# Late gate projections in the last attention group: their steps, their PSUM bank and the waits around the first FFN tile

A Trainium2 kernel in raw Bass, reviewed for correctness before it was run.

## The reference

~~~python
import numpy as np
import jax
import jax.numpy as jnp
def _softmax(x, axis=-1):
    return jax.nn.softmax(x, axis=axis)
def _gelu(x):
    return jax.nn.gelu(x, approximate=True)
def _silu(x):
    return jax.nn.silu(x)
def _sigmoid(x):
    return jax.nn.sigmoid(x)
def _layernorm(x, axis=-1, eps=1e-05):
    m = jnp.mean(x, axis=axis, keepdims=True)
    v = jnp.var(x, axis=axis, keepdims=True)
    return (x - m) / jnp.sqrt(v + eps)
def _scatter_add(tgt, idx, src, axis=0):
    return tgt.at[idx].add(src)
def _segment_sum(src, seg, n):
    return jax.ops.segment_sum(src, seg, n)
kernel_name = 'mk_flamingo_gated_d1_seqx_r4_eae122'
def setup_inputs(seed: int=0):
    np.random.seed(seed)
    _w = jnp.asarray
    def _rec_inputs():
        import jax
        import jax.numpy as jnp
        _rk = jax.random.key(seed)
        x = -0.000125 + 0.9999 * jax.random.normal(jax.random.fold_in(_rk, 1), (16, 100, 512), jnp.float32)
        _lenS = 100 - jax.random.randint(jax.random.fold_in(_rk, 7), (16,), 0, max(1, 100 // 4) + 1, jnp.int32)
        _lenS2 = 361 - jax.random.randint(jax.random.fold_in(_rk, 8), (16,), 0, max(1, 361 // 4) + 1, jnp.int32)
        _ctx_2048P = jax.random.normal(jax.random.fold_in(_rk, 11), (16, 16, 512), jnp.float32)
        _ctx_2048c = jax.random.dirichlet(jax.random.fold_in(_rk, 511), 0.3 * jnp.ones((16,), jnp.float32), (16, 361))
        _ctx_2048t = jnp.einsum('bsk,bkd->bsd', _ctx_2048c, _ctx_2048P)
        _ctx_2048t = _ctx_2048t * jax.lax.rsqrt(jnp.mean(jnp.square(_ctx_2048t)) + 1e-12) * 0.953939
        ctx_2048 = -0.000514642 + 1.00011 * (_ctx_2048t + 0.3 * jax.random.normal(jax.random.fold_in(_rk, 611), (16, 361, 512), jnp.float32))
        _validS = jnp.arange(100)[None, :] < _lenS[:, None]
        _validS2 = jnp.arange(361)[None, :] < _lenS2[:, None]
        _causal = jnp.tril(jnp.ones((100, 100), dtype=bool))
        mask_BxS2_bk0 = jnp.logical_not(jnp.broadcast_to(_validS2[:, :], (16, 361)))
        _g = jax.random.normal(jax.random.fold_in(_rk, 9001), (2, 1), jnp.float32)
        _g = jnp.sign(_g) * jnp.maximum(jnp.abs(_g), 1.0) + (_g == 0) * 1.0
        g_xattn = _g[0]
        g_ffn = _g[1]
        return (x, ctx_2048, mask_BxS2_bk0, g_xattn, g_ffn)
    x, ctx_2048, mask_BxS2_bk0, g_xattn, g_ffn = _rec_inputs()
    def _L0_xattn_setup():
        import jax, jax.numpy as jnp
        import numpy as np
        H = 512
        NH = 16
        HD = H // NH
        EPS = 1e-06
        def rmsnorm(x, w, eps=EPS):
            var = jnp.mean(x * x, axis=-1, keepdims=True)
            return x * jax.lax.rsqrt(var + eps) * w
        key = jax.random.key(seed)
        ks = jax.random.split(key, 9)
        B, L, M = (4, 1024, 64)
        s = 1.0 / np.sqrt(H)
        return {'hidden_states': jax.random.normal(ks[0], (B, L, H), dtype=jnp.float32), 'memory_tokens': jax.random.normal(ks[1], (B, M, H), dtype=jnp.float32), 'memory_mask': jax.random.randint(ks[2], (B, M), 0, 2).astype(bool), 'norm_w': jnp.ones((H,), dtype=jnp.float32), 'wq': jax.random.normal(ks[3], (H, H), dtype=jnp.float32) * s, 'wk': jax.random.normal(ks[4], (H, H), dtype=jnp.float32) * s, 'wv': jax.random.normal(ks[5], (H, H), dtype=jnp.float32) * s, 'wo': jax.random.normal(ks[6], (H, H), dtype=jnp.float32) * s, 'wg': jax.random.normal(ks[7], (H, H), dtype=jnp.float32) * s}
    _L0_xattn_all = _L0_xattn_setup()
    _L0_xattn_in = {k: v for k, v in _L0_xattn_all.items() if k in ('norm_w', 'wq', 'wk', 'wv', 'wo', 'wg')}
    del _L0_xattn_all
    def _L0_ffn_setup():
        import jax, jax.numpy as jnp
        import numpy as np
        _FP4_LUT = jnp.array([0.0, 0.5, 1.0, 1.5, 2.0, 3.0, 4.0, 6.0, -0.0, -0.5, -1.0, -1.5, -2.0, -3.0, -4.0, -6.0], dtype=jnp.float32)
        GROUP_SIZE = 128
        EPS = 1e-06
        def _dequant_fp4(packed_i32, scales_f16, group_size):
            out_f, in_p = packed_i32.shape
            w = packed_i32.astype(jnp.uint32)
            shifts = jnp.arange(8, dtype=jnp.uint32) * 4
            nib = w[:, :, None] >> shifts & jnp.uint32(15)
            vals = _FP4_LUT[nib.astype(jnp.int32)].reshape(out_f, in_p * 8)
            s = scales_f16.astype(jnp.float32).T
            s_full = jnp.repeat(s, group_size, axis=1)
            return vals * s_full
        key = jax.random.key(seed)
        k1, k2, k3, k4, k5 = jax.random.split(key, 5)
        B, S, H, I = (4, 512, 512, 1408)
        x = jax.random.normal(k1, (B, S, H), dtype=jnp.float32)
        gate_up_packed = jax.random.randint(k2, (2 * I, H // 8), 0, 2147483647, dtype=jnp.int32)
        gate_up_scales = jax.random.uniform(k3, (H // GROUP_SIZE, 2 * I), dtype=jnp.float32).astype(jnp.float16)
        down_packed = jax.random.randint(k4, (H, I // 8), 0, 2147483647, dtype=jnp.int32)
        down_scales = jax.random.uniform(k5, (I // GROUP_SIZE, H), dtype=jnp.float32).astype(jnp.float16)
        return {'x': x, 'gate_up_packed': gate_up_packed, 'gate_up_scales': gate_up_scales, 'down_packed': down_packed, 'down_scales': down_scales}
    _L0_ffn_all = _L0_ffn_setup()
    _L0_ffn_in = {k: v for k, v in _L0_ffn_all.items() if k in ('gate_up_packed', 'gate_up_scales', 'down_packed', 'down_scales')}
    del _L0_ffn_all
    return {'x': x, 'ctx_2048': ctx_2048, 'mask_BxS2_bk0': mask_BxS2_bk0, 'g_xattn': g_xattn, 'g_ffn': g_ffn, 'L0_xattn_norm_w': _L0_xattn_in['norm_w'], 'L0_xattn_wq': _L0_xattn_in['wq'], 'L0_xattn_wk': _L0_xattn_in['wk'], 'L0_xattn_wv': _L0_xattn_in['wv'], 'L0_xattn_wo': _L0_xattn_in['wo'], 'L0_xattn_wg': _L0_xattn_in['wg'], 'L0_ffn_gate_up_packed': _L0_ffn_in['gate_up_packed'], 'L0_ffn_gate_up_scales': _L0_ffn_in['gate_up_scales'], 'L0_ffn_down_packed': _L0_ffn_in['down_packed'], 'L0_ffn_down_scales': _L0_ffn_in['down_scales']}
def reference(x, ctx_2048, mask_BxS2_bk0, g_xattn, g_ffn, L0_xattn_norm_w, L0_xattn_wq, L0_xattn_wk, L0_xattn_wv, L0_xattn_wo, L0_xattn_wg, L0_ffn_gate_up_packed, L0_ffn_gate_up_scales, L0_ffn_down_packed, L0_ffn_down_scales):
    import jax
    import jax.numpy as jnp
    def _L0_xattn_ref(hidden_states, memory_tokens, memory_mask, norm_w, wq, wk, wv, wo, wg):
        import jax, jax.numpy as jnp
        import numpy as np
        H = 512
        NH = 16
        HD = H // NH
        EPS = 1e-06
        def rmsnorm(x, w, eps=EPS):
            var = jnp.mean(x * x, axis=-1, keepdims=True)
            return x * jax.lax.rsqrt(var + eps) * w
        B, L, C = hidden_states.shape
        M = memory_tokens.shape[1]
        scale = HD ** (-0.5)
        x = rmsnorm(hidden_states, norm_w)
        q = (x @ wq.T).reshape(B, L, NH, HD)
        k = (memory_tokens @ wk.T).reshape(B, M, NH, HD)
        v = (memory_tokens @ wv.T).reshape(B, M, NH, HD)
        attn = jnp.einsum('blhd,bmhd->bhlm', q, k) * scale
        attn = jnp.where(memory_mask[:, None, None, :], attn, -jnp.inf)
        attn = jax.nn.softmax(attn, axis=-1)
        attn = jnp.nan_to_num(attn, nan=0.0)
        out = jnp.einsum('bhlm,bmhd->blhd', attn, v).reshape(B, L, C)
        out = out @ wo.T
        gate = jax.nn.sigmoid(x @ wg.T)
        return gate * out
    def _L0_ffn_ref(x, gate_up_packed, gate_up_scales, down_packed, down_scales):
        import jax, jax.numpy as jnp
        import numpy as np
        _FP4_LUT = jnp.array([0.0, 0.5, 1.0, 1.5, 2.0, 3.0, 4.0, 6.0, -0.0, -0.5, -1.0, -1.5, -2.0, -3.0, -4.0, -6.0], dtype=jnp.float32)
        GROUP_SIZE = 128
        EPS = 1e-06
        def _dequant_fp4(packed_i32, scales_f16, group_size):
            out_f, in_p = packed_i32.shape
            w = packed_i32.astype(jnp.uint32)
            shifts = jnp.arange(8, dtype=jnp.uint32) * 4
            nib = w[:, :, None] >> shifts & jnp.uint32(15)
            vals = _FP4_LUT[nib.astype(jnp.int32)].reshape(out_f, in_p * 8)
            s = scales_f16.astype(jnp.float32).T
            s_full = jnp.repeat(s, group_size, axis=1)
            return vals * s_full
        I = gate_up_packed.shape[0] // 2
        w_gu = _dequant_fp4(gate_up_packed, gate_up_scales, GROUP_SIZE)
        w_down = _dequant_fp4(down_packed, down_scales, GROUP_SIZE)
        gate_up = jnp.einsum('bsh,oh->bso', x, w_gu)
        gate, up = (gate_up[..., :I], gate_up[..., I:])
        h = jax.nn.silu(gate) * up
        y = jnp.einsum('bsi,hi->bsh', h, w_down)
        rms = jnp.sqrt(jnp.mean(y * y, axis=-1, keepdims=True) + EPS)
        return y / rms
    x = x + jnp.tanh(g_xattn[0]) * _L0_xattn_ref(_layernorm(x, axis=-1), ctx_2048, mask_BxS2_bk0, L0_xattn_norm_w, L0_xattn_wq, L0_xattn_wk, L0_xattn_wv, L0_xattn_wo, L0_xattn_wg)
    x = x + jnp.tanh(g_ffn[0]) * _L0_ffn_ref(_layernorm(x, axis=-1), L0_ffn_gate_up_packed, L0_ffn_gate_up_scales, L0_ffn_down_packed, L0_ffn_down_scales)
    return x
_drawn_inputs = setup_inputs
def setup_inputs(seed=0):
    import zlib
    import numpy as np
    out = dict(_drawn_inputs(seed))
    spreads = {'L0_xattn_norm_w': (1.0, 0.2)}
    factors = {}
    for name, (base, spread) in spreads.items():
        noise = np.random.default_rng([zlib.crc32(name.encode()), seed]).standard_normal(out[name].shape)
        drawn = base * np.exp(spread * noise) if base else spread * noise
        out[name] = jnp.asarray(drawn.astype(out[name].dtype))
    for name, factor in factors.items():
        out[name] = (out[name] * factor).astype(out[name].dtype)
    return out
~~~

## The kernel before

This version passed the check below.

Parts that the change does not touch are left out, as marked.

~~~python
from contextlib import ExitStack
import numpy as np
import concourse.bass as bass
from concourse import mybir
F32, F32R, BF16, F16 = mybir.dt.float32, mybir.dt.float32r, mybir.dt.bfloat16, mybir.dt.float16
I32, I16, U8 = mybir.dt.int32, mybir.dt.int16, mybir.dt.uint8
ALU = mybir.AluOpType
ACT = mybir.ActivationFunctionType
AXIS_X = mybir.AxisListType.X
B, L, D = 16, 100, 512
M = 361
HEADS, HD = 16, 32
KT = D // 128
NB = 4
GROUPS = B // NB
GT = NB * L
HG = 4
HPG = HEADS // HG
TAIL = 96
KC = NB * TAIL
CHUNK = 128
CHUNKS = KC // CHUNK
STEPS = HEADS
SEGMENTS = (((0, 96, 0), (96, 32, 1)), ((0, 64, 0), (64, 64, 1)), ((0, 32, 0), (32, 32, 1), (64, 64, 1)))
VW = HD + 2
HALF = D // 2
VALUES_SET = 2 + sum(len(rows) for rows in SEGMENTS)
FF = 1408
FT = FF // 128
TOKENS = B * L
TG = 320
FGROUPS = TOKENS // TG
ROWS = (128, 128, 64)
OTILES = tuple(min(128, TOKENS - n) for n in range(0, TOKENS, 128))
RING = 2 * TG
TILES_BESIDE = [[n for n, rows in enumerate(OTILES) if TG * (j - 1) < 128 * n + rows <= TG * j] for j in range(FGROUPS + 1)]
FP4_UNIT = 16384.0
MASKED = 1e30
KINDS = "uduudu"
PIECES = len(KINDS) * (GROUPS - 1)
UP_PIECES, DOWN_PIECES = KINDS.count("u") * (GROUPS - 1), KINDS.count("d") * (GROUPS - 1)
LEFT = [sum(1 if k == "u" else 2 for k in KINDS[:q]) for q in range(len(KINDS) + 1)]
LN_EPS, RMS_EPS = 1e-5, 1e-6
def build(nc, x, ctx_tail, ctx_full, mask, mask_tail, g_xattn, g_ffn, norm_w, wq, wk, wv, wo, wg,
          packed, gu_scales, dn_scales, identity, shifts, x1_dram, gu_dram, dn_dram, out):
    es = ExitStack()
    with es:
        def sem(name):
            return es.enter_context(nc.semaphore(name))
        def sb(stack, name, shape, dt):
            return stack.enter_context(nc.sbuf_tensor(name, shape, dt))
# ... lines 52 to 76 left out
        FIRST, OTHERS = slice(0, 128), slice(128, D)
# ... lines 78 to 150 left out
        bank = [es.enter_context(nc.psum_tensor(f"bank{i}", [128, 512], F32)) for i in range(8)]
        SC, PT, PV = bank[2:6], bank[6], bank[7]
        FLAGS = bank[7]
# ... lines 154 to 174 left out
        s_xa = [sem(f"residual_loaded{s}") for s in range(2)]
        s_pj, s_pjhi, s_pjlo = sem("projected"), sem("projection_hi"), sem("projection_lo")
        s_g, s_o = sem("gate_projected"), sem("out_projected")
        s_sc, s_max, s_exp = sem("scores_ready"), sem("max_ready"), sem("exp_done")
        s_pt, s_pthi, s_ptlo = sem("probsT_ready"), sem("probsT_hi"), sem("probsT_lo")
        s_pv, s_inv, s_on = sem("attn_ready"), sem("inverse_ready"), sem("attn_normed")
        s_pvlow, s_pvsum = sem("attn_low_copied"), sem("attn_summed")
        s_gate, s_gated, s_x1 = sem("gate_ready"), sem("gated_ready"), sem("x1_ready")
        f_load, f_ctxhi, f_ctx, f_bias = sem("full_loaded"), sem("full_ctx_hi"), sem("full_ctx_split"), sem("full_bias")
        f_ln, f_pow, f_xn = sem("full_ln_chain"), sem("full_rstd"), sem("full_xn_ready")
# ... lines 185 to 200 left out
        s_bln, s_bpow, s_mn = sem("ffn_ln_chain"), sem("ffn_rstd"), sem("mn_ready")
        s_mt, s_mthi, s_mtlo = sem("mT_ready"), sem("mT_hi"), sem("mT_lo")
        s_gu, s_ea, s_ed = sem("gate_up_ready"), sem("group_scaled_act"), sem("group_scaled_dve")
        s_gate_sum, s_up_sum = sem("gate_summed"), sem("up_summed")
# ... lines 205 to 208 left out
        HI, LO = 0, 1
# ... lines 210 to 212 left out
        STATS_AT, NORMED_AT, TURNED_AT = 6, {7: 0, 8: 1, 9: 2}, {8: 0, 9: 1, 10: 2}
        FIRST_AT = {11: 0, 12: 1, 13: 2, 14: 3, 15: 4}
        AT_LAST = ("H", 5, "T3", 6, "O0", "O1", 7, "O2", "O3", 8, 9, 10)
        STATS_BESIDE, NORM_BESIDE, TURN_BESIDE = (0, 1, 2), (3, 4, 5), (5, 7, 9)
# ... lines 217 to 231 left out
            return bank[PRODUCT_BANK[FT * j + t, KT * i + k]]
        def ring(first, count):
            return slice(first % RING, first % RING + count)
        def chunks_beside(j, t):
            chunks = [(n, c) for n in TILES_BESIDE[j] for c in range(FT)]
            per = len(TILES_BESIDE[j])
            return chunks[per * t:per * t + per]
        def tiles_done(j, t):
            if t == 0:
                j, t = j - 1, FT
            return [n for n, c in chunks_beside(j, t - 1) if c == FT - 1] if j > 0 else []
        def phase_barrier(engine):
            engine.sem_inc(s_pa, 1)
            engine.wait_ge(s_pa, 5)
        PASSES = ((HI, HI), (HI, LO), (LO, HI))
        def product(out_ap, lhs, rhs, tiles):
            last = None
            for t in range(tiles):
                for p, (a, b) in enumerate(PASSES):
                    last = nc.tensor.matmul(out_ap, lhs(a, t), rhs(b, t), start=t == 0 and p == 0,
                                            stop=t == tiles - 1 and p == 2)
            return last
        def product_lo_last(out_ap, lhs, rhs, tiles, wait_hi, wait_lo):
            wait_hi()
            for t in range(tiles):
                for p, a in enumerate((HI, LO)):
                    nc.tensor.matmul(out_ap, lhs(a, t), rhs(HI, t), start=t == 0 and p == 0, stop=False)
            last = None
            for t in range(tiles):
                wait_lo(t)
                last = nc.tensor.matmul(out_ap, lhs(HI, t), rhs(LO, t), start=False, stop=t == tiles - 1)
            return last
        HEAD = ["X0", "X1", "X2", "X3", "Q0", "K0"]
        BESIDE = {0: ["Q1", "B0"], 1: ["K1", "T3", "B1"], 2: ["O0"], 3: ["O1", "B2"], 4: ["Q2", "O2"], 5: ["O3", "K2", "T0"],
                  6: ["G0"], 7: ["Q3", "G1"], 8: ["K3", "X0"], 9: ["T1", "G2", "X1"], 10: ["G3", "X2"], 11: ["X3", "K0"],
                  12: ["Q0"], 13: ["T2", "A0"], 14: ["A1"], 15: ["A2"]}
        LOOP_FROM, AHEAD, SCORES_AT = 6, 2, 2
        IN_STEPS = []
        for i in range(LOOP_FROM, LOOP_FROM + STEPS):
            IN_STEPS += ([f"S{(i // HPG + 1) % HG}"] if i % HPG == SCORES_AT else []) + BESIDE[i % STEPS]
        USERS = IN_STEPS[IN_STEPS.index("X0"):] + IN_STEPS[:IN_STEPS.index("X0")]
        OF_LAST = [n for n in USERS if n[0] in "GTO" and n not in IN_STEPS[:IN_STEPS.index("X0")] and n != "T0"]
        OF_LAST += [n for n in ("S2", "S3") if n not in IN_STEPS[:IN_STEPS.index("X0")]]
        CYCLE = [n for n in USERS if n[0] != "S"]
        SPLIT_JOBS = [n for n in CYCLE if n[0] in "XQKABT"]
        NORM_AT = {6: (0, 1), 7: (2, 3)}
        CTX_AT = {9: (0, 1), 10: (2, 3)}
        MASK_AT = 11
        STAGES = [(q, stage) for q in range(len(KINDS)) for stage in range(5 if KINDS[q] == "d" else 4)]
        DECODE_AT = {((LOOP_FROM + n // 2) % STEPS, 1): STAGES[n:n + 2] for n in range(0, len(STAGES), 2)}
        CONTEXT_AT = 13
        FIRST_CYCLE = HEAD + [n for n in CYCLE if n not in OF_LAST and n not in HEAD]
        LAST_CYCLE = [n for n in CYCLE if n in OF_LAST]
        SPLIT_OF_LAST = sum(n[0] == "T" for n in OF_LAST)
        def order(c):
            return {0: FIRST_CYCLE, GROUPS: LAST_CYCLE}.get(c, CYCLE) if isinstance(c, int) else CYCLE
        BANK_OF = dict(G0=0, Q3=2, G1=1, K3=0, X0=3, T1=2, G2=1, X1=0, G3=1, X2=0, X3=2, K0=1, Q0=0, T2=2, A0=1, A1=0, A2=2,
                       Q1=1, B0=3, K1=0, T3=2, B1=3, O0=1, O1=0, B2=2, Q2=1, O2=0, O3=1, K2=0, T0=1)
        BANK_OF_FIRST = {**BANK_OF, **dict(X0=3, X1=0, X2=4, X3=2, A0=0, A1=1, A2=0)}
        BANK_OF_THIRD = {**BANK_OF, **dict(G0=0, G1=1, Q3=2, K3=0)}
        BANK_OF_LAST = {**BANK_OF, **dict(T1=2, G2=0, G3=0, T2=1, T3=1, O0=1, O1=5, O2=1, O3=5)}
        def users(c):
            if not isinstance(c, int) or 0 < c < GROUPS:
                return USERS
            if c == GROUPS:
                return [n for n in USERS if n in OF_LAST]
            return HEAD + ["S0"] + [n for n in USERS if n not in OF_LAST and n not in HEAD and n != "S0"]
        def bank_of(c, name):
            return ({0: BANK_OF_FIRST, GROUPS - 1: BANK_OF_THIRD, GROUPS: BANK_OF_LAST}.get(c, BANK_OF) if isinstance(c, int) else BANK_OF)[name]
        def job_bank(c, name):
            return bank[bank_of(c, name)]
        def split_count(c, name):
            if isinstance(c, int) and c in (0, GROUPS):
                before = len(SPLIT_JOBS) * c - SPLIT_OF_LAST if c else 0
                return before + [n for n in order(c) if n in SPLIT_JOBS].index(name) + 1
            return len(SPLIT_JOBS) * c - SPLIT_OF_LAST + SPLIT_JOBS.index(name) + 1
        def owner(c, name):
            return c - 1 if name in OF_LAST else c
        def exists(c, name):
            return not isinstance(c, int) or (1 <= c if name in OF_LAST else 0 <= c < GROUPS)
        def before_in_bank(c, name, number):
            while True:
                at = users(c).index(name) if name else len(users(c))
                for other in reversed(users(c)[:at]):
                    if number in range(2, 6) if other[0] == "S" else bank_of(c, other) == number:
                        return c, other
                c, name = c - 1, None
                if isinstance(c, int) and c < 0:
                    return None
        def beside(g, i):
            jobs = [(g + (i >= LOOP_FROM and IN_STEPS.index(n) >= IN_STEPS.index("X0")), n) for n in BESIDE[i]]
            return [job for job in jobs if exists(*job)]
        def step_ahead(g, i):
            g, i = (g, i + AHEAD) if i + AHEAD < STEPS else (g + 1, i + AHEAD - STEPS)
            return [(g, i)] if not isinstance(g, int) or g < GROUPS else []
        def scores_at(g, i):
            if i % HPG != SCORES_AT:
                return []
            g, hg = (g, i // HPG + 1) if i // HPG + 1 < HG else (g + 1, 0)
            return [(g, hg)] if not isinstance(g, int) or g < GROUPS else []
        def last_step(g, i):
            return (g, i - 1) if i else (g - 1, STEPS - 1)
        def value_cols(name, vh, rows, blk):
            c, half = int(name[1]), "AB".index(name[0])
            cols = slice(HPG * 2 * VW * half, HPG * 2 * VW * (half + 1))
            return vb[vh][rows, c, blk, cols].rearrange("p (h w) -> p h w", w=VW)[:, :, 0:HD]
        def tails_do(engine):
            engine.wait_ge(s_setup, SETUP)
            return engine.value_load(tailsdo[0:1, 0:1], min_val=0, max_val=1)
        FULL_JOBS = [f"V{c}" for c in range(CHUNKS)] + ["X"] + [f"{k}{hg}" for hg in range(HG) for k in "KQT"]
        def full_count(b, name):
            return len(FULL_JOBS) * b + FULL_JOBS.index(name) + 1
        SETUP = 8
        PV_LOW = 256
        FJ, FO = bank[0], bank[1]
        @block.sync
        def _(sp):
            sp.dma_start(gates[:, 0:1], g_xattn.unsqueeze(0).broadcast_to([128, 1])).then_inc(s_gates, 16)
            sp.dma_start(gates[:, 1:2], g_ffn.unsqueeze(0).broadcast_to([128, 1])).then_inc(s_gates, 16)
            sp.dma_start(maskall[:, :], mask).then_inc(s_mask, 16)
            for b in range(NB):
                sp.dma_start(xn[:, b, :], x[b]).then_inc(s_x[b], 16)
            sp.dma_start(ident[:, :], identity).then_inc(s_ident, 16)
            sp.dma_start(normw[:, :], norm_w).then_inc(s_normw, 16)
            def load_weight(name, w):
                sp.dma_start(raw[name][:, :, :], w.rearrange("(k p) n -> p k n", p=128)).then_inc(s_w[name], 16)
            def load_tail_mask(g):
# ... lines 359 to 374 left out
            def load_tokens(g, b):
                sp.wait_ge(s_pj, split_count(g, f"X{b}"))
                sp.dma_start(xn[:, b, :], x[bass.ds(NB * (g + 1) + b, 1)].rearrange("o t d -> (o t) d")).then_inc(s_x[b], 16)
            def load_context(g):
# ... lines 379 to 447 left out
            def cycle(g, last=False):
                for i in range(LOOP_FROM, LOOP_FROM + STEPS):
                    i %= STEPS
                    for place in range(3):
                        for unit in DECODE_AT.get((i, place), ()):
                            behind_decoding(g, *unit, last)
                    for name in BESIDE[i]:
                        if name[0] == "X" and not last:
                            load_tokens(g + 1, int(name[1]))
# ... lines 457 to 460 left out
                    elif i == CONTEXT_AT:
                        sp.wait_ge(s_pj, split_count(GROUPS - 1, "X3"))
                        for b in range(NB):
                            sp.wait_ge(s_x1st[b], 32)
# ... lines 465 to 486 left out
            with sp.If(tails_do(sp)):
# ... lines 488 to 496 left out
                all_kept()
                sp.wait_ge(s_pj, split_count(GROUPS - 1, "B2"))
                load_gate_up(range(0, 4))
                sp.wait_ge(s_pj, split_count(GROUPS - 1, "Q3"))
                load_gate_up(range(4, 5))
                sp.wait_ge(s_pj, split_count(GROUPS - 1, "K3"))
                load_gate_up(range(5, FT))
                load_down(range(0, 1))
# ... lines 505 to 522 left out
            with sp.Else():
                sp.wait_ge(s_pjlo, len(HEAD))
                sp.wait_ge(s_mb, 1)
                full_loads(0)
# ... lines 527 to 546 left out
        def _(pool):
            nc.gpsimd.memset(halfpow[:, :], -0.5).then_inc(s_pconst, 1)
            nc.gpsimd.memset(ones[:, :], 1.0).then_inc(s_pconst, 1)
            def mask_bias(g):
                wait_apart(pool, s_mraw, 16 * (g + 1))
                if not isinstance(g, int) or g:
                    wait_apart(pool, s_sc, STEPS * g)
                nc.gpsimd.tensor_scalar(mb[:, :], mraw[:, :], 1.0, MASKED, ALU.subtract, ALU.mult).then_inc(s_mb, 1)
# ... lines 555 to 569 left out
            def step(g, i, last=False):
                if not isinstance(g, int) or g or i:
                    attn_norm(*last_step(g, i))
                if last and i == STATS_AT:
# ... lines 574 to 651 left out
            with pool.If(tails_do(pool)):
                for i in range(LOOP_FROM):
                    step(0, i)
                    if i < KT:
                        weight_lo("wo", i)
                with pool.Fori(0, GROUPS - 1) as g:
                    for i in range(LOOP_FROM, STEPS):
                        step(g, i)
                    for i in range(LOOP_FROM):
                        step(g + 1, i)
                for i in range(LOOP_FROM, STEPS):
                    step(GROUPS - 1, i, True)
                for part_of in AT_LAST:
                    if part_of == "H":
                        attn_norm(GROUPS - 1, STEPS - 1)
                    elif isinstance(part_of, int):
                        ffn_tile(0, part_of)
                rest()
# ... lines 670 to 682 left out
        def _(act):
# ... lines 684 to 691 left out
            def ctx_hi(g, k):
                if k == 0:
                    act.wait_ge(s_ctx, 16 * (g + 1))
                    if not isinstance(g, int) or g:
                        act.wait_ge(s_pj, split_count(g - 1, "K3"))
                nc.scalar.activation(ctxT[HI][:, k, :], ctx_raw[:, k, :], ACT.Copy).then_inc(s_ctxhi, 1)
            def job_hi(c, name):
                n = int(name[1])
                src = job_bank(c, name)
                if name[0] == "G":
                    act.wait_ge(s_g, NB * owner(c, name) + n + 1)
                    if not isinstance(owner(c, name), int) or owner(c, name):
                        act.wait_ge(s_x1st[n], 16 * owner(c, name) + 16)
                    nc.scalar.activation(gate[n][:, :], src[0:L, :], ACT.Tanh, scale=0.5).then_inc(s_gate, 1)
                    return
                act.wait_ge(s_pj, split_count(c, name))
                if name[0] in "AB":
                    for first, count, blk in SEGMENTS[n]:
# ... lines 710 to 722 left out
            def exp_step(g, i):
                n = STEPS * g + i
                act.wait_ge(s_max, n + 1)
                if not isinstance(n, int) or n >= 2:
                    act.wait_ge(s_pt, n - 1)
                for b in range(NB):
# ... lines 729 to 731 left out
            def probsT_hi(g, i):
                n = STEPS * g + i
                act.wait_ge(s_pt, n + 1)
                if not isinstance(n, int) or n >= 2:
                    act.wait_ge(s_pv, n - 1)
                nc.scalar.activation(pT[i % 2][HI][:, :, :].rearrange("k c t -> k (c t)"), PT[:, 0:CHUNKS * L],
                                     ACT.Copy).then_inc(s_pthi, 1)
            def attn_low(g, i):
                n = STEPS * g + i
                act.wait_ge(s_pv, n + 1)
                if not isinstance(n, int) or n:
                    act.wait_ge(s_pvsum, n)
                nc.scalar.activation(pv_low[:, :], PV[0:L, PV_LOW:PV_LOW + NB * VW], ACT.Copy).then_inc(s_pvlow, 1)
            def step(g, i, last=False):
                probsT_hi(g, i)
                if not isinstance(g, int) or g or i:
                    attn_low(*last_step(g, i))
                for ahead in step_ahead(g, i):
# ... lines 750 to 860 left out
            with act.If(tails_do(act)):
# ... lines 862 to 866 left out
                job_hi(0, "A2")
                for i in range(LOOP_FROM):
                    step(0, i)
                    for name in ("wg", "wo") if i < KT else ():
# ... lines 871 to 878 left out
                for part_of in AT_LAST:
                    if part_of == "H":
                        attn_low(GROUPS - 1, STEPS - 1)
                    elif part_of == "T3":
                        job_hi(GROUPS, "T3")
                    elif isinstance(part_of, int):
                        ffn_tile(0, part_of)
                rest()
            with act.Else():
# ... lines 888 to 890 left out
                act.wait_ge(s_vones, 2)
                act.wait_ge(s_pjlo, len(HEAD))
                with act.Fori(0, B) as b:
                    act.wait_ge(f_load, 48 * b + 48)
# ... lines 895 to 921 left out
        def _(dve):
# ... lines 923 to 932 left out
            def job_lo(c, name):
                n = int(name[1])
                dve.wait_ge(s_pjhi, split_count(c, name))
                src = job_bank(c, name)
                if name[0] in "AB":
# ... lines 938 to 949 left out
                else:
                    last = nc.vector.tensor_tensor(oT[LO][:, n, :], src[:, 0:GT], oT[HI][:, n, :].bitcast(F32), ALU.subtract)
                last.then_inc(s_pjlo, 1)
            def layer_stats(g, b):
                c = 3 * (NB * g + b)
# ... lines 955 to 974 left out
            def attn_sum(g, i):
                n = STEPS * g + i
                dve.wait_ge(s_pvlow, n + 1)
                if not isinstance(n, int) or n >= 2:
                    dve.wait_ge(s_on, n - 1)
                pv = PV[0:L, 0:NB * VW].rearrange("t (b w) -> t b w", w=VW)
                nc.vector.reciprocal(rinv[:, i % 4, :].unsqueeze(2), pv[:, :, HD:HD + 1]).then_inc(s_inv, 1)
                nc.vector.tensor_tensor(pv_sum[i % 2][:, :], PV[0:L, 0:NB * VW], pv_low[:, :], ALU.add).then_inc(s_pvsum, 1)
            def output(g, b):
                n = NB * g + b
                dve.wait_ge(s_gate, n + 1)
                dve.wait_ge(s_o, n + 1)
                nc.vector.scalar_tensor_tensor(gate[b][:, :], gate[b][:, :], 1.0, job_bank(g + 1, f"O{b}")[0:L, :],
# ... lines 988 to 992 left out
            def step(g, i, last=False, cycle=None):
# ... lines 994 to 1001 left out
                dequant(0)
                if not isinstance(g, int) or g or i:
                    attn_sum(*last_step(g, i))
                if i % HPG == SCORES_AT:
# ... lines 1006 to 1059 left out
            SIGN, MAGNITUDE = 0x80008000 - (1 << 32), 0x0E000E00
# ... lines 1061 to 1123 left out
            def mT_lo(j, m):
                rows = ROWS[m]
                dve.wait_ge(s_mthi, 3 * j + m + 1)
                nc.vector.tensor_tensor(mT[j % 2][LO][:, :, 128 * m:128 * m + rows],
                                        turned(j, m)[:, 0:KT * rows].rearrange("p (k t) -> p k t", k=KT),
                                        mT[j % 2][HI][:, :, 128 * m:128 * m + rows].bitcast(F32), ALU.subtract).then_inc(s_mtlo, 1)
            def full_lo(b, name):
                dve.wait_ge(f_pjhi, full_count(b, name))
# ... lines 1132 to 1211 left out
            with dve.If(tails_do(dve)):
# ... lines 1213 to 1215 left out
                for c in range(CHUNKS):
                    job_lo(0, f"A{c}")
                for i in range(LOOP_FROM):
                    step(0, i)
                    if i < KT:
                        weight_lo("wg", i)
                scales_cast()
                with dve.Fori(0, GROUPS - 1) as g:
                    for i in range(LOOP_FROM, STEPS):
                        step(g, i, cycle=g)
                    for i in range(LOOP_FROM):
                        step(g + 1, i, cycle=g)
                for i in range(LOOP_FROM, STEPS):
                    step(GROUPS - 1, i, True)
                for part_of in AT_LAST:
                    if part_of == "H":
                        attn_sum(GROUPS - 1, STEPS - 1)
                    elif part_of == "T3":
                        job_lo(GROUPS, "T3")
                    elif isinstance(part_of, int):
                        ffn_tile(0, part_of)
                    else:
                        output(GROUPS - 1, int(part_of[1]))
                rest()
            with dve.Else():
                queries_lo(OTHERS, KT)
                for k in range(KT):
                    weight_lo("wg", k)
                dve.wait_ge(s_pjlo, len(HEAD))
                dve.wait_ge(s_vones, VALUES_SET)
                dve.wait_ge(s_mb, 1)
# ... lines 1247 to 1312 left out
        def _(pe):
            def open_bank(c, name, number):
# ... lines 1315 to 1321 left out
                elif other[0] == "G":
                    pe.wait_ge(s_gate, NB * owner(c, other) + n + 1)
                elif other[0] == "O":
                    pe.wait_ge(s_gated, NB * c + n + 1)
                else:
                    pe.wait_ge(s_pjlo, split_count(c, other))
            def job(c, name):
                n = int(name[1])
                dst = job_bank(c, name)
                open_bank(c, name, bank_of(c, name))
                if name[0] in "AB":
                    cols = slice(HALF * "AB".index(name[0]), HALF * "AB".index(name[0]) + HALF)
                    last = product(dst[:, 0:HALF], lambda a, k: ctxT[a][:, k, CHUNK * n:CHUNK * n + CHUNK],
                                   lambda a, k: W["wv"][a][:, k, cols], KT)
# ... lines 1336 to 1346 left out
                elif name[0] == "Q":
                    weights, tokens = (lambda a, k: W["wq"][a][:, k, 128 * n:128 * n + 128]), (lambda a, k: xT[a][:, k, :])
                    if n == 0:
                        last = product_lo_last(dst[:, 0:GT], weights, tokens, KT, lambda: pe.wait_ge(s_pjhi, split_count(c, "X3")),
                                               lambda k: pe.wait_ge(s_pjlo, split_count(c, "X3")) if k == 0 else None)
                    else:
                        last = product(dst[:, 0:GT], weights, tokens, KT)
# ... lines 1354 to 1361 left out
                else:
                    pe.wait_ge(s_pjhi, split_count(c, "T3"))
                    for k in range(KT):
                        for half in (HI, LO):
                            nc.tensor.matmul(dst[0:L, :], oT[HI][:, k, L * n:L * n + L], W["wo"][half][:, k, :],
                                             start=k == 0 and half == HI, stop=False)
                    pe.wait_ge(s_pjlo, split_count(c, "T3"))
                    for k in range(KT):
                        last = nc.tensor.matmul(dst[0:L, :], oT[LO][:, k, L * n:L * n + L], W["wo"][HI][:, k, :],
# ... lines 1371 to 1374 left out
            def scores(g, hg):
                n = STEPS * g + HPG * hg
                behind = max(f"K{hg}", f"Q{hg}", key=order(g).index)
                if hg == 0:
                    pe.wait_ge(s_mb, g + 1)
                for h in range(HPG):
                    open_bank(g + 1 if f"S{hg}" in OF_LAST else g, f"S{hg}", 2 + h)
                    nc.tensor.matmul(SC[h][0:L, 0:KC], ones[HD * h:HD * h + 1, :], mb[HD * h:HD * h + 1, :], start=True, stop=False)
                pe.wait_ge(s_pjhi, split_count(g, behind))
                for p, (qh, kh) in enumerate(PASSES):
                    if p == 1:
                        pe.wait_ge(s_pjlo, split_count(g, behind))
                    for b in range(NB):
                        keys = slice(TAIL * b, TAIL * b + TAIL)
# ... lines 1389 to 1391 left out
                            last = nc.tensor.matmul(SC[h][0:L, keys], qT[qh][rows, L * b:L * b + L], kT[kh][rows, keys],
                                                    start=False, stop=done)
                            if done:
                                last.then_inc(s_sc, 1)
            def transpose_probs(g, i):
                n = STEPS * g + i
                pe.wait_ge(s_exp, n + 1)
                if not isinstance(n, int) or n:
                    pe.wait_ge(s_ptlo, n)
                for c in range(CHUNKS):
                    last = nc.tensor.transpose(PT[:, L * c:L * c + L], probs[i % 2][:, CHUNK * c:CHUNK * c + CHUNK], ident[0:L, 0:L])
                last.then_inc(s_pt, 1)
            def attend(g, i):
                n = STEPS * g + i
                pe.wait_ge(s_ptlo, n + 1)
                if i in (0, STEPS // 2):
                    pe.wait_ge(s_pjlo, split_count(g, "B2" if i else "A2"))
                if not isinstance(n, int) or n:
                    pe.wait_ge(s_pvsum, n)
                both = PV[0:L, :].rearrange("t (a w) -> t a w", a=2)
                for c in (0, 2, 1):
                    cols = slice(VW * c, VW * c + 2 * VW)
                    nc.tensor.matmul(both[:, :, cols].rearrange("t a (b w) -> t a b w", w=VW), pT[i % 2][HI][:, c, :],
                                     vb_both[:, :, c, :, VW * i:VW * i + VW], start=c == 0, stop=False)
                    last = nc.tensor.matmul(both[:, 0, cols].rearrange("t (b w) -> t b w", w=VW), pT[i % 2][LO][:, c, :],
                                            vb[HI][:, c, :, VW * i:VW * i + VW], start=False, stop=c == 1)
                last.then_inc(s_pv, 1)
            def step(g, i, last=False):
                transpose_probs(g, i)
                if not isinstance(g, int) or g or i:
                    attend(*last_step(g, i))
                for ahead in scores_at(g, i):
                    scores(*ahead)
                if isinstance(g, int) and (g, i) == (0, 5):
                    pe.wait_ge(s_split["wg"], KT)
                for c, name in beside(g, i):
                    job(c, name)
                if isinstance(g, int) and (g, i) == (0, 0):
                    pe.wait_ge(s_split["wk"], 1 + KT)
                if last and i in TURNED_AT:
                    if i == min(TURNED_AT):
                        pe.wait_ge(s_gate, NB * (GROUPS - 1) + 2)
                    transpose_tile(0, TURNED_AT[i])
                if last and i in FIRST_AT:
                    ffn_tile(0, FIRST_AT[i], True)
            pe.wait_ge(s_pconst, 2)
            pe.wait_ge(s_setup, 5)
            nc.tensor.matmul(FLAGS[0:L, 0:2 * B], ones[0:B, :], flagdiag[:, :, :].rearrange("p f b -> p (f b)"), start=True, stop=True)\
              .then_inc(s_flags, 1)
            pe.wait_ge(s_ident, 16)
            for b in range(NB):
                job(0, f"X{b}")
            pe.wait_ge(s_split["wq"], KT)
            job(0, "Q0")
            pe.wait_ge(s_split["wk"], 1)
            job(0, "K0")
            def transpose_tile(j, m):
                rows = ROWS[m]
                wait_apart(pe, s_mn, 3 * j + m + 1)
                if j == 2 and m == 0:
                    pe.wait_ge(s_mtlo, 6)
                elif j != 1 and (j or m):
                    pe.wait_ge(s_mtlo, 3 * j + m)
                for k in range(KT):
                    last = nc.tensor.transpose(turned(j, m)[:, rows * k:rows * k + rows],
                                               mn[m][0:rows, 128 * k:128 * k + 128], ident[0:rows, 0:rows])
                last.then_inc(s_mt, 1)
            def open_bank_of(n, p, beside_attention):
                if BEFORE[n, p] is not None:
                    n, p = BEFORE[n, p]
                    if p % KT < 2:
                        pe.wait_ge(s_ea, 4 * n + 2 * (p // KT) + p % KT + 1)
                    else:
                        pe.wait_ge(s_ed, 4 * n + 2 * (p // KT) + p % KT - 1)
                elif PRODUCT_BANK[n, p] == 5:
                    pe.wait_ge(s_gated, NB * (GROUPS + 1))
                elif beside_attention and PRODUCT_BANK[n, p] == 0:
                    pe.wait_ge(s_gate, NB * GROUPS)
                elif beside_attention:
                    pe.wait_ge(s_exp, STEPS * GROUPS - HPG + PRODUCT_BANK[n, p] - 1)
            def full_job(b, name):
                n = int(name[1:] or 0)
                if name == FULL_JOBS[0]:
                    pe.wait_ge(f_ctx, b + 3 + CHUNKS)
                else:
                    pe.wait_ge(f_pjlo, full_count(b, name) - 1)
                if name[0] == "V":
                    last = product(FJ[:, :], lambda a, k: ctxT[a][:, k, CHUNK * n:CHUNK * n + CHUNK],
                                   lambda a, k: W["wv"][a][:, k, :], KT)
                elif name[0] == "X":
                    pe.wait_ge(f_xn, b + 1)
                    for k in range(KT):
                        last = nc.tensor.transpose(FJ[:, L * k:L * k + L], xn[:, 0, 128 * k:128 * k + 128], ident[0:L, 0:L])
                elif name[0] == "Q":
                    last = product(FJ[:, 0:L], lambda a, k: W["wq"][a][:, k, 128 * n:128 * n + 128],
                                   lambda a, k: xT[a][:, k, 0:L], KT)
                elif name[0] == "K":
                    last = product(FJ[:, 0:KC], lambda a, k: W["wk"][a][:, k, 128 * n:128 * n + 128],
                                   lambda a, k: ctxT[a][:, k, :], KT)
                else:
                    pe.wait_ge(f_on, HEADS * b + HPG * n + HPG)
                    last = nc.tensor.transpose(FJ[:, 0:L], o[0][:, 0, :], ident[0:L, 0:L])
                last.then_inc(f_pj, 1)
            def products(j, t, i, beside_attention):
                if t == 0 and i == 0:
                    pe.wait_ge(s_mtlo, 3 * j + 3)
                if j == 0 and i == 0:
                    pe.wait_ge(s_wgu[t], 16)
                for k in range(KT):
                    open_bank_of(FT * j + t, KT * i + k, beside_attention)
                    for half in (HI, LO):
                        last = nc.tensor.matmul(product_bank(j, t, i, k)[:, 0:TG], wgu[t][:, k, 128 * i:128 * i + 128], mT[j % 2][half][:, k, :],
                                                start=half == HI, stop=half == LO)
                    last.then_inc(s_gu, 1)
# ... lines 1506 to 1536 left out
            with pe.If(tails_do(pe)):
# ... lines 1538 to 1543 left out
                pe.wait_ge(s_split["wq"], 2 * KT)
                for i in range(LOOP_FROM):
                    step(0, i)
                pe.wait_ge(s_split["wo"], KT)
                with pe.Fori(0, GROUPS - 1) as g:
                    for i in range(LOOP_FROM, STEPS):
                        step(g, i)
                    for i in range(LOOP_FROM):
                        step(g + 1, i)
                for i in range(LOOP_FROM, STEPS):
                    step(GROUPS - 1, i, True)
                for part_of in AT_LAST:
                    if part_of == "H":
                        attend(GROUPS - 1, STEPS - 1)
                    elif isinstance(part_of, int):
                        ffn_tile(0, part_of, True)
                    else:
                        job(GROUPS, part_of)
                rest()
            with pe.Else():
                for name, parts in (("wq", 2 * KT), ("wk", 1 + KT), ("wv", KT), ("wg", KT), ("wo", KT)):
                    pe.wait_ge(s_split[name], parts)
                pe.wait_ge(s_pjlo, len(HEAD))
                with pe.Fori(0, B) as b:
                    for name in FULL_JOBS[0:CHUNKS + 1]:
# ... lines 1569 to 1604 left out
INPUTS = ("x", "ctx_tail", "ctx_full", "mask", "mask_tail", "g_xattn", "g_ffn", "norm_w", "wq", "wk", "wv", "wo", "wg",
# ... lines 1606 to 1639 left out
def kernel(**inputs):
# ... lines 1641 to 1645 left out
    for name in INPUTS:
        a = np.ascontiguousarray(laid[name])
        arrays[f"in_{name}"] = a
        args.append(nc.dram_tensor(f"in_{name}", a.shape, mybir.dt.from_np(a.dtype), kind="ExternalInput").ap())
    args.append(nc.dram_tensor("x1_scratch", (B, L, D), F32, kind="Internal").ap())
    args.append(nc.dram_tensor("gate_up_scratch", (UP_PIECES, 128, 2 * D), F32, kind="Internal").ap())
    args.append(nc.dram_tensor("down_scratch", (2 * DOWN_PIECES, 128, 2 * D), F32, kind="Internal").ap())
    args.append(nc.dram_tensor("out_x", (B, L, D), F32, kind="ExternalOutput").ap())
# ... lines 1654 to 1657 left out
~~~

## The change

In the last group, the gate projections G2 and G3 leave steps 9 and 10, where the first FFN token tiles are being normalised and transposed. They run at steps 11 and 12 instead, beside the first gate/up products. They take bank 1, which the transposes have finished with by then, so bank 0 needs only K3 to be drained before FFN products may open it. The first FFN weights products thus no longer wait for the last two gates.

~~~diff
--- before.py
+++ after.py
@@ -264,8 +264,9 @@
         HEAD = ["X0", "X1", "X2", "X3", "Q0", "K0"]
         BESIDE = {0: ["Q1", "B0"], 1: ["K1", "T3", "B1"], 2: ["O0"], 3: ["O1", "B2"], 4: ["Q2", "O2"], 5: ["O3", "K2", "T0"],
                   6: ["G0"], 7: ["Q3", "G1"], 8: ["K3", "X0"], 9: ["T1", "G2", "X1"], 10: ["G3", "X2"], 11: ["X3", "K0"],
                   12: ["Q0"], 13: ["T2", "A0"], 14: ["A1"], 15: ["A2"]}
+        BESIDE_OF_LAST = {**BESIDE, 9: ["T1"], 10: [], 11: ["G2"], 12: ["G3"]}
         LOOP_FROM, AHEAD, SCORES_AT = 6, 2, 2
         IN_STEPS = []
         for i in range(LOOP_FROM, LOOP_FROM + STEPS):
             IN_STEPS += ([f"S{(i // HPG + 1) % HG}"] if i % HPG == SCORES_AT else []) + BESIDE[i % STEPS]
@@ -288,9 +289,9 @@
         BANK_OF = dict(G0=0, Q3=2, G1=1, K3=0, X0=3, T1=2, G2=1, X1=0, G3=1, X2=0, X3=2, K0=1, Q0=0, T2=2, A0=1, A1=0, A2=2,
                        Q1=1, B0=3, K1=0, T3=2, B1=3, O0=1, O1=0, B2=2, Q2=1, O2=0, O3=1, K2=0, T0=1)
         BANK_OF_FIRST = {**BANK_OF, **dict(X0=3, X1=0, X2=4, X3=2, A0=0, A1=1, A2=0)}
         BANK_OF_THIRD = {**BANK_OF, **dict(G0=0, G1=1, Q3=2, K3=0)}
-        BANK_OF_LAST = {**BANK_OF, **dict(T1=2, G2=0, G3=0, T2=1, T3=1, O0=1, O1=5, O2=1, O3=5)}
+        BANK_OF_LAST = {**BANK_OF, **dict(T1=2, G2=1, G3=1, T2=1, T3=1, O0=1, O1=5, O2=1, O3=5)}
         def users(c):
             if not isinstance(c, int) or 0 < c < GROUPS:
                 return USERS
             if c == GROUPS:
@@ -318,9 +319,10 @@
                 c, name = c - 1, None
                 if isinstance(c, int) and c < 0:
                     return None
         def beside(g, i):
-            jobs = [(g + (i >= LOOP_FROM and IN_STEPS.index(n) >= IN_STEPS.index("X0")), n) for n in BESIDE[i]]
+            names = BESIDE_OF_LAST[i] if isinstance(g, int) and g == GROUPS - 1 else BESIDE[i]
+            jobs = [(g + (i >= LOOP_FROM and IN_STEPS.index(n) >= IN_STEPS.index("X0")), n) for n in names]
             return [job for job in jobs if exists(*job)]
         def step_ahead(g, i):
             g, i = (g, i + AHEAD) if i + AHEAD < STEPS else (g + 1, i + AHEAD - STEPS)
             return [(g, i)] if not isinstance(g, int) or g < GROUPS else []
@@ -1424,8 +1426,10 @@
                     scores(*ahead)
                 if isinstance(g, int) and (g, i) == (0, 5):
                     pe.wait_ge(s_split["wg"], KT)
                 for c, name in beside(g, i):
+                    if last and name == "G2":
+                        pe.wait_ge(s_mtlo, 3)
                     job(c, name)
                 if isinstance(g, int) and (g, i) == (0, 0):
                     pe.wait_ge(s_split["wk"], 1 + KT)
                 if last and i in TURNED_AT:
@@ -1465,9 +1469,9 @@
                         pe.wait_ge(s_ed, 4 * n + 2 * (p // KT) + p % KT - 1)
                 elif PRODUCT_BANK[n, p] == 5:
                     pe.wait_ge(s_gated, NB * (GROUPS + 1))
                 elif beside_attention and PRODUCT_BANK[n, p] == 0:
-                    pe.wait_ge(s_gate, NB * GROUPS)
+                    pe.wait_ge(s_pjlo, split_count(GROUPS - 1, "K3"))
                 elif beside_attention:
                     pe.wait_ge(s_exp, STEPS * GROUPS - HPG + PRODUCT_BANK[n, p] - 1)
             def full_job(b, name):
                 n = int(name[1:] or 0)
~~~

## The check

The check is the build for the chip, then a run in the instruction-level simulator with its race detector on. The run must end, and the outputs must be finite and agree with the reference within bounds. The ways it can end:

A. it passes
B. a data race: two accesses to the same memory (SBUF, PSUM or DRAM) that nothing orders, a PSUM bank conflict among them
C. a semaphore race: a wait that different increments can meet, or an increment or clear that is not ordered with a wait and can change what the wait sees
D. deadlock or hang: instructions wait on each other for ever, whether the build finds the cycle, the simulator stops, or the run times out
E. NaN or inf turns up in an output or on the way
F. wrong values: finite, but they differ from the reference by more than the check allows
G. a read of memory that was never written or still holds another tile's data, or an access out of bounds
H. the build refuses the kernel: no space, an operand or instruction that the hardware rules do not allow, or a check of the builder such as low-precision accumulation
I. the chip stops the program with an error

## The review, before the run

**Which trips change.** `beside` selects `BESIDE_OF_LAST` only for a Python int equal to 3. The loops pass `g` and `g + 1` as loop values, so only the unrolled `step(GROUPS - 1, i, True)` for i = 6..15 sees it. There the jobs become T1 at 9, none at 10, G2 at 11, G3 at 12 and T2 at 13. The X, K and Q names dropped from steps 9 to 12 would be cycle 4 jobs, which `exists` rejects. No job is lost or doubled, and G0..G3 keep their order, so the `s_g` and `s_gate` counts hold.

**Bank 1, transposes then G2.** The step-8 wait `pe.wait_ge(s_gate, NB * (GROUPS - 1) + 2)` is G1's drain, and G1 is in bank 1 in the third cycle. So the three `transpose_tile(0, m)` calls at steps 8 to 10 use bank 1.
- `open_bank` for G2 finds only (3, G1), which is `s_gate` 14. That does not cover the transposes.
- The added `pe.wait_ge(s_mtlo, 3)` does cover them. `mT_lo` waits on `s_mthi`, so both the ACT and the DVE reads are ordered before G2.

**Bank 1 afterwards.** `users(4)` is T1, G2, S3, G3, T2, T3, O0 and so on.
- G3 finds G2 and waits `s_gate` 12+2+1 = 15.
- T2 finds G3 and waits 16.
- T3 finds T2, and O0 finds T3.
- S3 now runs before G2 although the list puts it after. S3 only searches banks 2 to 5, and G2 is in bank 1, so the answer is unchanged.

**Bank 0.** No cycle 4 job lives there now. Its last attention user is K3 (`BANK_OF_THIRD` K3=0, step 8, after G0). The new wait is `split_count(3, "K3")` = 66 − 3 + 22 = 85 on `s_pjlo`. DVE raises it after waiting for ACT's `s_pjhi`, so both readers are done. The wait sits under `beside_attention`, and the visible calls passing True are all on the tails path.

**Deadlock.**
- PE at step 11 transposes probs and attends step 10 before it waits for `s_mtlo` 3. `products` for tile 0 already asked for the same value in that step.
- The third transpose is issued by PE at step 10, so the wait needs ACT and DVE only to finish their step-10 split.
- The danger would be ACT doing `mT_hi(0, 2)` after `job_hi` of G2 in step 11. The shared `TURNED_AT` table makes step 10 far likelier, but those lines are not shown.
- G3 needs only ACT's G2 evacuation. To open bank 1, T2 needs only G3's. Either order of jobs and FFN work on ACT gets through.

**Gate buffers.** `job_hi` still waits `s_x1st[n]` 64 before overwriting `gate[n]`. `output` still waits `s_gate` n+1 and `s_o`.

**Least trusted place.** G3 still reads `xT` and `W["wg"]` at step 12, now after `ffn_tile(0, 0)` has started. Before, every FFN product followed G3 in PE order, so any FFN buffer laid over `xT` or `wg` and written by ACT, DVE or Pool was ordered through `s_gu`. That implicit order is gone for tile 0.
- The visible reloads are tied to the last reader: wv to B2, wq to Q3, wk and the context to K3.
- By size, wk plus `ctxT` is 16 + 12 = 28 KiB. That equals six 4 KiB gate/up tiles plus one 4 KiB down tile, if a down tile holds hi and lo.
- What lies over `wg` and `xT` is not visible.
- `mT[0]` cannot be over `xT`, because the old version already wrote it at step 8, before G2 and G3.
- The location of the tile-0 sums and h is not visible.

**Numerics, shapes and layout.** The matmuls and operands are the same and only the bank differs. Each gate output is [100, 512], one bank. G is not a split job, so split counts do not move.

Chances: A 0.68, B 0.16, C 0.01, D 0.10, E 0.01, F 0.02, G 0.01, H 0.01, I 0.00.

Forecast: A

## The result

The version passed the check. It also gave the right result on a Trainium2 chip.

## An earlier try

An earlier version of this change failed with a data race:

~~~text
PsumBankConflict: PSUM bank conflict (core 0): Activation READ(bank1) and the earlier PE WRITE(bank1) both use PSUM bank 1, partitions 0-31, and nothing orders them: the earlier instruction is PE instruction #2494 and engine Activation is only synchronized with PE instructions through #2474. Two engines may not access one 2048-byte PSUM bank within the same 32-partition quadrant at the same time, reads included and whether or not their bytes overlap (here partitions 0-99 on PE and 0-127 on Activation): the bank is one single-ported RAM per partition and the hardware does not arbitrate. On trn2 the NEFF runs to completion and NRT reports TRAINIUM_NC_ERROR_TYPE_PSUM_COLLISION (NRT_EXEC_COMPLETED_WITH_ERR, code 1004), a colliding read can return corrupted data and a colliding Activation or DVE write is mostly dropped; measured for every pairing of a PE write, an Activation read or write and a DVE read or write in one block, clean across quadrants and across banks. Order the two with a semaphore wait, or put them on different banks. (neuron-cc's scheduler fences such pairs, in a pass concourse does not run; Tile serializes the accesses to each PSUM bank.)
[cut]
~~~

From that version to this one:

~~~diff
--- before.py
+++ after.py
@@ -1421,18 +1421,20 @@
             def step(g, i, last=False):
                 transpose_probs(g, i)
                 if not isinstance(g, int) or g or i:
                     attend(*last_step(g, i))
                 for ahead in scores_at(g, i):
                     scores(*ahead)
                 if isinstance(g, int) and (g, i) == (0, 5):
                     pe.wait_ge(s_split["wg"], KT)
                 for c, name in beside(g, i):
+                    if last and name == "G2":
+                        pe.wait_ge(s_mtlo, 3)
                     job(c, name)
                 if isinstance(g, int) and (g, i) == (0, 0):
                     pe.wait_ge(s_split["wk"], 1 + KT)
                 if last and i in TURNED_AT:
                     if i == min(TURNED_AT):
                         pe.wait_ge(s_gate, NB * (GROUPS - 1) + 2)
                     transpose_tile(0, TURNED_AT[i])
                 if last and i in FIRST_AT:
                     ffn_tile(0, FIRST_AT[i], True)
~~~

## Which parts matter

Each of these was run through the same check:

- the change without its part at lines 1428 to 1428 (from `job(c, name)`) of the kernel before: failed with a data race ("PsumBankConflict: PSUM bank conflict (core 0): Activation READ(bank1) and the earlier PE WRITE(bank1) both use PSUM bank 1, partitions 0-31, and nothing orders them: the earlier instruction is PE instruction #2494 and engine Activation is only synchronized with PE instructions through #2474. Two engines may not access one 2048-byte PSUM bank within the same 32-partition quadrant at the same time, reads included and whether or not their bytes overlap (here partitions 0-99 on PE and 0-127 on Activation): the bank is one single-ported RAM per partition and ")
- the change without its part at lines 1469 to 1469 (from `pe.wait_ge(s_gate, NB * GROUPS)`) of the kernel before: deadlocked ("DeadlockException: Deadlock detected! / simulate(): machine quiescent with 44 timeline(s) still parked — deadlock: /   core 0 I-10064: parked on DeviceAcquire { device: Engine { engine: PE, component: WAIT_STAGE }, role: OTHER, parts: DeviceParts { mask: 65535, mode: 0 } }")

## Why

**Bank 1: the transposes, then G2.** In the last group, `transpose_tile(0, m)` runs on PE at steps 8, 9 and 10. The third transpose is at step 10, so G2 at step 11 follows it in PE order. PE order alone does not protect the readers, because ACT and DVE still have to split that tile out of the bank.

The bank bookkeeping does not see this user. `users(4)` lists attention jobs only, so `before_in_bank` for G2 in bank 1 steps back to (3, G1) and `open_bank` waits for `s_gate` 12 + 1 + 1 = 14. PE had already met that value at step 8, through `pe.wait_ge(s_gate, NB * (GROUPS - 1) + 2)`.

The line that orders the two is `pe.wait_ge(s_mtlo, 3)`. `mT_lo` first waits `dve.wait_ge(s_mthi, 3 * j + m + 1)` and then increments `s_mtlo`. The count of 3 therefore says that both engines have finished with all three tiles.

The earlier try, and the run without that part, lack only this wait. Both end in the same PSUM bank conflict on bank 1, PE on partitions 0-99 and Activation on 0-127. PE's side fits a gate job, whose output `job_hi` reads as `src[0:L, :]`, and Activation's side fits the high split of a transposed tile.

**Bank 1 afterwards.** G3 finds G2 before it and waits for `s_gate` 15. T2 finds G3 and waits for 16. These waits come from `BANK_OF_LAST` with no extra line, because all of these jobs are in the list.

**Bank 0: the first FFN products.** With G2 and G3 moved away, the last attention user of bank 0 is K3. The new wait is `pe.wait_ge(s_pjlo, split_count(GROUPS - 1, "K3"))`, which is 66 − 3 + 22 = 85. DVE's `job_lo` raises it after waiting for `s_pjhi`, so both readers are done.

The old wait, `pe.wait_ge(s_gate, NB * GROUPS)`, had to go for progress too, not only for the earlier start that the change aims at. Its value is 16, and only the evacuation of G3 brings `s_gate` to 16. In PE's code order `ffn_tile(0, 0, True)` is at step 11, and `job` for G3 is at step 12. With the old line the waiter comes first: PE would wait for a gate that PE itself has yet to issue.

The run without this part deadlocks, and the message shows an instruction parked on acquiring PE's wait stage. The message does not name the semaphore, but the code order explains it. At step 12 the job comes before `ffn_tile(0, 1, True)`, so if this wait is the one that blocks, its product belongs to tile 0.

**Progress of the added wait.** `products` for tile 0 asks for `s_mtlo` 3 later in the same step. The added wait asks for it one job earlier, and all three transposes are already behind it on PE.

**Counts.** The gates keep their order G0 to G3, and G is not in `SPLIT_JOBS`. Neither `s_g`, `s_gate` nor the split counts move.

**What is not settled.** `PRODUCT_BANK`, the body of `ffn_tile` and ACT's last steps are left out above. That no FFN buffer overlies `xT` or `wg` too early rests on the clean race check. Whether the change saves time is not run.

## On a chip

The simulator reports two accesses to one bank that nothing orders, while on the chip the outcome depends on timing. Where the accesses meet, the Trainium skill's page "PSUM — Partial Sum Buffer" says that the run completes with status 1004 and may return wrong data; where they do not meet, the gate could still overwrite a tile before it is read. This version has the wait, passed the race check and also gave the right result on a Trainium2 chip. How many chip runs were made, and how fast they were, is not shown.

## The review in hindsight

The forecast was right. The deciding step was in the bank 1 section: `open_bank` for G2 yields only `s_gate` 14, "That does not cover the transposes", and the added `s_mtlo` wait does. That is the race that the earlier try shows.

One thing was missed. The bank 0 section checks that the K3 wait is sufficient, but it never asks what the replaced wait for `s_gate` 16 would do once G3 sits at step 12. Placing `ffn_tile(0, 0, True)` at step 11 beside G3 at step 12 points to a wait by PE on its own later job if tile 0 opens bank 0, and the run that kept the old wait deadlocked, so this edit was required. The deadlock section looked at the new `s_mtlo` wait, at ACT's order and at what G3 and T2 need, but not at the bank 0 wait.

The place named least trustworthy, FFN buffers laid over `xT` or `wg`, did not fail. It was a fair doubt, since the lines that settle it are left out.

## What to carry to other kernels

When a job moves to another step and another bank, list every user of the new bank, including those that the bank table does not know; a wait derived from the table can already be met while another engine still reads the bank. Then recheck each wait that counted the moved job: if its waiter now comes before the job in the same engine's order, the engine waits on itself. Here leaving out the first kind of edit gave a PSUM bank conflict, and leaving out the second gave a deadlock.
